# A change to a kernel

A Trainium2 kernel in Tile for eight cores. Each change is traced through the code before it is run; then its result is given, and at the end why.

## The reference

~~~python
import numpy as np
import jax
import jax.numpy as jnp
def _softmax(x, axis=-1):
    return jax.nn.softmax(x, axis=axis)
def _gelu(x):
    return jax.nn.gelu(x, approximate=True)
def _silu(x):
    return jax.nn.silu(x)
def _sigmoid(x):
    return jax.nn.sigmoid(x)
def _layernorm(x, axis=-1, eps=1e-05):
    m = jnp.mean(x, axis=axis, keepdims=True)
    v = jnp.var(x, axis=axis, keepdims=True)
    return (x - m) / jnp.sqrt(v + eps)
def _scatter_add(tgt, idx, src, axis=0):
    return tgt.at[idx].add(src)
def _segment_sum(src, seg, n):
    return jax.ops.segment_sum(src, seg, n)
kernel_name = 'mk_adaln_d1_jaxref_r8_a4953c'
def setup_float32(seed: int=0):
    np.random.seed(seed)
    _w = jnp.asarray
    def _L0_attn_setup():
        import jax, jax.numpy as jnp
        import numpy as np
        import math
        DIM_EMBD = 128
        N_HEADS = 16
        DIM_HEAD = DIM_EMBD // N_HEADS
        LAMBDA_INIT = 0.8
        EPS = 1e-05
        key = jax.random.key(0)
        ks = jax.random.split(key, 9)
        B, N = (2, 256)
        d2 = 2 * DIM_HEAD * N_HEADS
        xavier = lambda k, shp: jax.random.uniform(k, shp, jnp.float32, -1.0, 1.0) * math.sqrt(6.0 / (shp[0] + shp[1]))
        return {'X': jax.random.normal(ks[0], (B, N, DIM_EMBD), jnp.float32), 'W_q': xavier(ks[1], (d2, DIM_EMBD)), 'W_k': xavier(ks[2], (d2, DIM_EMBD)), 'W_v': xavier(ks[3], (d2, DIM_EMBD)), 'W_o': xavier(ks[4], (DIM_EMBD, d2)), 'lambda_q1': jax.random.normal(ks[5], (N_HEADS, DIM_HEAD), jnp.float32), 'lambda_k1': jax.random.normal(ks[6], (N_HEADS, DIM_HEAD), jnp.float32), 'lambda_q2': jax.random.normal(ks[7], (N_HEADS, DIM_HEAD), jnp.float32), 'lambda_k2': jax.random.normal(ks[8], (N_HEADS, DIM_HEAD), jnp.float32), 'rms_scale': jnp.ones((2 * DIM_HEAD,), jnp.float32)}
    _L0_attn_in = _L0_attn_setup()
    def _L0_ffn_setup():
        import jax, jax.numpy as jnp
        import numpy as np
        TOP_K = 2
        NUM_EXPERTS = 8
        B, T, H, F = (4, 256, 128, 512)
        key = jax.random.key(0)
        ks = jax.random.split(key, 6)
        s_in = 1.0 / np.sqrt(H)
        s_ff = 1.0 / np.sqrt(F)
        return {'x': jax.random.normal(ks[0], (B, T, H), dtype=jnp.float32), 'router_w': jax.random.normal(ks[1], (NUM_EXPERTS, H), dtype=jnp.float32) * s_in, 'router_b': jax.random.normal(ks[2], (NUM_EXPERTS,), dtype=jnp.float32) * 0.01, 'gate_w': jax.random.normal(ks[3], (NUM_EXPERTS, F, H), dtype=jnp.float32) * s_in, 'up_w': jax.random.normal(ks[4], (NUM_EXPERTS, F, H), dtype=jnp.float32) * s_in, 'down_w': jax.random.normal(ks[5], (NUM_EXPERTS, H, F), dtype=jnp.float32) * s_ff}
    _L0_ffn_in = _L0_ffn_setup()
    _L0_c = _w((lambda *s: np.random.randn(*s).astype(np.float32) * 0.05)(32, 128))
    _L0_wmod = _w((lambda *s: np.random.randn(*s).astype(np.float32) * 0.05)(128, 6 * 128) * 128 ** (-0.5))
    _d = {'L0_attn_X': _L0_attn_in['X'], 'L0_attn_W_q': _L0_attn_in['W_q'], 'L0_attn_W_k': _L0_attn_in['W_k'], 'L0_attn_W_v': _L0_attn_in['W_v'], 'L0_attn_W_o': _L0_attn_in['W_o'], 'L0_attn_lambda_q1': _L0_attn_in['lambda_q1'], 'L0_attn_lambda_k1': _L0_attn_in['lambda_k1'], 'L0_attn_lambda_q2': _L0_attn_in['lambda_q2'], 'L0_attn_lambda_k2': _L0_attn_in['lambda_k2'], 'L0_attn_rms_scale': _L0_attn_in['rms_scale'], 'L0_ffn_router_w': _L0_ffn_in['router_w'], 'L0_ffn_router_b': _L0_ffn_in['router_b'], 'L0_ffn_gate_w': _L0_ffn_in['gate_w'], 'L0_ffn_up_w': _L0_ffn_in['up_w'], 'L0_ffn_down_w': _L0_ffn_in['down_w'], 'L0_c': _L0_c, 'L0_wmod': _L0_wmod}
    _x0 = _d['L0_attn_X']
    _d['L0_attn_X'] = jax.random.normal(jax.random.fold_in(jax.random.key(0), 1), (32, 256, 128), dtype=_x0.dtype)
    del _x0
    return _d
def reference_float32(L0_attn_X, L0_attn_W_q, L0_attn_W_k, L0_attn_W_v, L0_attn_W_o, L0_attn_lambda_q1, L0_attn_lambda_k1, L0_attn_lambda_q2, L0_attn_lambda_k2, L0_attn_rms_scale, L0_ffn_router_w, L0_ffn_router_b, L0_ffn_gate_w, L0_ffn_up_w, L0_ffn_down_w, L0_c, L0_wmod):
    def _L0_attn_ref(X, W_q, W_k, W_v, W_o, lambda_q1, lambda_k1, lambda_q2, lambda_k2, rms_scale):
        import jax, jax.numpy as jnp
        import numpy as np
        import math
        DIM_EMBD = 128
        N_HEADS = 16
        DIM_HEAD = DIM_EMBD // N_HEADS
        LAMBDA_INIT = 0.8
        EPS = 1e-05
        B, N, _ = X.shape
        H, dh = (N_HEADS, DIM_HEAD)
        def split_heads(Y):
            return Y.reshape(B, N, H, 2 * dh).transpose(0, 2, 1, 3)
        Q = split_heads(X @ W_q.T)
        K = split_heads(X @ W_k.T)
        V = split_heads(X @ W_v.T)
        Q1, Q2 = (Q[..., :dh], Q[..., dh:])
        K1, K2 = (K[..., :dh], K[..., dh:])
        lam = jnp.exp(jnp.sum(lambda_q1 * lambda_k1, -1)) - jnp.exp(jnp.sum(lambda_q2 * lambda_k2, -1)) + LAMBDA_INIT
        lam = lam[None, :, None, None]
        scaling = 1.0 / math.sqrt(dh)
        causal = jnp.tril(jnp.ones((N, N), jnp.bool_))
        neg_inf = jnp.float32(-jnp.inf)
        A1 = jnp.einsum('bhqd,bhkd->bhqk', Q1, K1) * scaling
        A2 = jnp.einsum('bhqd,bhkd->bhqk', Q2, K2) * scaling
        A1 = jnp.where(causal, A1, neg_inf)
        A2 = jnp.where(causal, A2, neg_inf)
        attn = jax.nn.softmax(A1, -1) - lam * jax.nn.softmax(A2, -1)
        O = jnp.einsum('bhqk,bhkd->bhqd', attn, V)
        rms = jnp.sqrt(jnp.mean(O * O, -1, keepdims=True) + EPS)
        O = O / rms * rms_scale * (1.0 - LAMBDA_INIT)
        O = O.transpose(0, 2, 1, 3).reshape(B, N, H * 2 * dh)
        return O @ W_o.T
    def _L0_ffn_ref(x, router_w, router_b, gate_w, up_w, down_w):
        import jax, jax.numpy as jnp
        import numpy as np
        TOP_K = 2
        NUM_EXPERTS = 8
        B, T, H, F = (4, 256, 128, 512)
        logits = jnp.einsum('bth,eh->bte', x, router_w) + router_b
        topv, topi = jax.lax.top_k(logits, TOP_K)
        gates = jax.nn.softmax(topv, axis=-1)
        def body(acc, inputs):
            e, gw, uw, dw = inputs
            w = jnp.sum(gates * (topi == e), axis=-1)
            h = jax.nn.silu(jnp.einsum('bth,fh->btf', x, gw)) * jnp.einsum('bth,fh->btf', x, uw)
            y = jnp.einsum('btf,hf->bth', h, dw)
            return (acc + y * w[..., None], None)
        init = jnp.zeros_like(x)
        xs = (jnp.arange(NUM_EXPERTS), gate_w, up_w, down_w)
        out, _ = jax.lax.scan(body, init, xs)
        return out
    x = L0_attn_X
    mod = (_silu(L0_c) @ L0_wmod).reshape(L0_c.shape[0], 6, 1, -1)
    sa, ca, ga, sb, cb, gb = (mod[:, 0], mod[:, 1], mod[:, 2], mod[:, 3], mod[:, 4], mod[:, 5])
    ga = (2 * (ga >= 0) - 1) * jnp.maximum(jnp.abs(ga), 0.25)
    gb = (2 * (gb >= 0) - 1) * jnp.maximum(jnp.abs(gb), 0.25)
    h = _layernorm(x, axis=-1) * (1 + ca) + sa
    x = x + ga * _L0_attn_ref(h, L0_attn_W_q, L0_attn_W_k, L0_attn_W_v, L0_attn_W_o, L0_attn_lambda_q1, L0_attn_lambda_k1, L0_attn_lambda_q2, L0_attn_lambda_k2, L0_attn_rms_scale)
    h = _layernorm(x, axis=-1) * (1 + cb) + sb
    x = x + gb * _L0_ffn_ref(h, L0_ffn_router_w, L0_ffn_router_b, L0_ffn_gate_w, L0_ffn_up_w, L0_ffn_down_w)
    return x
_drawn_inputs = setup_float32
def setup_float32(seed=0):
    import zlib
    import numpy as np
    out = dict(_drawn_inputs(seed))
    spreads = {'L0_attn_rms_scale': (1.0, 0.6)}
    factors = {'L0_ffn_router_b': 22.641}
    for name, (base, spread) in spreads.items():
        noise = np.random.default_rng([zlib.crc32(name.encode()), seed]).standard_normal(out[name].shape)
        drawn = base * np.exp(spread * noise) if base else spread * noise
        out[name] = jnp.asarray(drawn.astype(out[name].dtype))
    for name, factor in factors.items():
        out[name] = (out[name] * factor).astype(out[name].dtype)
    return out
def setup_inputs():
    return {k: jnp.asarray(v).astype(jnp.bfloat16) for k, v in setup_float32(0).items()}
def reference(**inputs):
    out = reference_float32(**{k: v.astype(jnp.float32) for k, v in inputs.items()})
    return jax.tree.map(lambda v: v.astype(jnp.bfloat16), out)
~~~

## The kernel

This version passes the check below.

~~~python
import concourse.bass as bass
import concourse.tile as tile
from concourse import mybir
from concourse.masks import make_identity
F32 = mybir.dt.float32
BF16 = mybir.dt.bfloat16
ALU = mybir.AluOpType
AF = mybir.ActivationFunctionType
I32 = mybir.dt.int32
AX = mybir.AxisListType
def input_shard_spec():
    sh = ("core_a", "core_b", "hbm")
    return {
        "L0_attn_X": (sh, None, None),
        "L0_c": (sh, None),
    }
def kernel(tc, ins, outs):
    nc = tc.nc
    pe, dve, act, pool, sp = nc.tensor, nc.vector, nc.scalar, nc.gpsimd, nc.sync
    x_in = ins["L0_attn_X"]
    NT, NB, NE = 8, 4, 8
    with (
        tc.sbuf_pool(name="const", bufs=1) as cst,
        tc.sbuf_pool(name="work", bufs=2) as wk,
        tc.sbuf_pool(name="probs", bufs=2) as wp,
        tc.psum_pool(name="psc", bufs=2) as psc,
        tc.psum_pool(name="pac", bufs=1) as pac,
        tc.psum_pool(name="pgu", bufs=2) as pgu,
        tc.psum_pool(name="pms", bufs=1) as pms,
    ):
        def view(t, shape, dt):
            n = 1
            for d in shape[1:]:
                n *= d
            t = t[:] if dt == F32 else t[:].bitcast(dt)
            t = t[:shape[0], :n]
            if len(shape) == 3:
                t = t.rearrange("p (a b) -> p a b", b=shape[2])
            elif len(shape) == 4:
                t = t.rearrange("p (a b c) -> p a b c", b=shape[2], c=shape[3])
            return t
        def misc(shape, dt=F32):
            return view(pms.tile([128, 512], F32, name="ms", tag="ms"), shape, dt)
        def gbank(shape, dt=F32):
            return view(pgu.tile([128, 512], F32, name="gu", tag="gu"), shape, dt)
        def acbank(shape, dt=F32):
            return view(pac.tile([128, 512], F32, name="ac", tag="ac"), shape, dt)
        def sbank():
            return psc.tile([128, 2, 512], F32, name="sc", tag="sc")
        x_sb = cst.tile([128, NT, 128], BF16, name="x_sb")
        xv = x_in.rearrange("b (s p) d -> p (b s) d", p=128)
        wraw = cst.tile([128, 6, 128], BF16, name="wraw")
        c_sb = cst.tile([4, 128], BF16, name="c_sb")
        wmod = cst.tile([128, 768], BF16, name="wmod")
        def wload(eng, i, n):
            eng.dma_start(out=wraw[:, 2 * i:2 * i + 2, :], in_=ins[n].rearrange("(a p) d -> p a d", p=128))
        act.dma_start(out=c_sb[:], in_=ins["L0_c"][:, :])
        sp.dma_start(out=x_sb[:, 0:2, :], in_=xv[:, 0:2, :])
        act.dma_start(out=wmod[:], in_=ins["L0_wmod"][:, :])
        wload(sp, 1, "L0_attn_W_k")
        wload(sp, 0, "L0_attn_W_q")
        wload(sp, 2, "L0_attn_W_v")
        sp.dma_start(out=x_sb[:, 2:8, :], in_=xv[:, 2:8, :])
        lam_raw = cst.tile([128, 4, 128], BF16, name="lam_raw")
        for i, n in enumerate(["lambda_q1", "lambda_k1", "lambda_q2", "lambda_k2"]):
            sp.dma_start(out=lam_raw[:, i, :], in_=ins["L0_attn_" + n].rearrange("h d -> (h d)").partition_broadcast(128))
        wo_raw = cst.tile([128, 256], BF16, name="wo_raw")
        sp.dma_start(out=wo_raw[:], in_=ins["L0_attn_W_o"][:, :])
        rms_bc = cst.tile([128, 16], BF16, name="rms_bc")
        sp.dma_start(out=rms_bc[:], in_=ins["L0_attn_rms_scale"][:].partition_broadcast(128))
        rb_bc = cst.tile([128, 8], BF16, name="rb_bc")
        sp.dma_start(out=rb_bc[:], in_=ins["L0_ffn_router_b"][:].partition_broadcast(128))
        rw_raw = cst.tile([8, 128], BF16, name="rw_raw")
        sp.dma_start(out=rw_raw[:], in_=ins["L0_ffn_router_w"][:, :])
        guT = wp.tile([128, 2, 2, 4, 512], BF16, name="guT", tag="pb1")
        dT = wp.tile([128, 4, 2, 512], BF16, name="dT", tag="pb0")
        sp.dma_start_transpose(out=dT[:].rearrange("p c e f -> p c (e f)"), in_=ins["L0_ffn_down_w"].rearrange("e h f -> (e h) f"))
        for j, n in enumerate(("gate", "up")):
            sp.dma_start_transpose(out=guT[:, j].rearrange("p e r f -> p (e r f)").unsqueeze(1),
                                   in_=ins["L0_ffn_%s_w" % n].rearrange("e f h -> (e f) h"))
        act.preload_act_table_set("natural_log_exp_and_others")
        guW = cst.tile([128, 2, 2, 4, 512], BF16, name="guW")
        dW = cst.tile([128, 8, 4, 128], BF16, name="dW")
        ident = cst.tile([128, 128], BF16, name="ident")
        make_identity(nc, ident[:])
        epsb = cst.tile([128, 1], F32, name="epsb")
        dve.memset(epsb[:], 1e-5)
        maskq = cst.tile([128, 12], F32, name="maskq")
        dve.tensor_reduce(out=maskq[:], in_=ident[:, 1:97].rearrange("p (j d) -> p j d", d=8), axis=AX.X, op=ALU.add)
        onec = cst.tile([128, 1], F32, name="onec")
        dve.tensor_copy(out=onec[:], in_=ident[:, 0:1])
        pk4 = cst.tile([128, 32, 4], BF16, name="pk4")
        for i in range(4):
            dve.memset(pk4[:, :, i], float(16 ** i))
        pool.affine_select(out=pk4[:], in_=pk4[:], pattern=[[-4, 32], [-1, 4]], compare_op=ALU.is_equal, fill=0.0,
                           base=127, channel_multiplier=-1)
        pack = cst.tile([128, 32], BF16, name="pack")
        with nc.allow_low_precision(reason="one non-zero power of two per sum"):
            dve.tensor_reduce(out=pack[:], in_=pk4[:], axis=AX.X, op=ALU.add)
        tagc = cst.tile([128, 1], F32, name="tagc")
        for b2 in range(4):
            dve.memset(tagc[32 * b2:32 * b2 + 32, :], float(8 * (b2 % 2) * 0x1111))
        onesh = cst.tile([128, 3, 128], BF16, name="onesh")
        dve.memset(onesh[:, 0], 1.0)
        dve.memset(onesh[:, 1:3], 0.0)
        dve.memset(onesh[:, 1, 0:64], 1.0)
        dve.memset(onesh[:, 2, 64:128], 1.0)
        xlh = [cst.tile([128, 2, 2, 128], BF16, name="xlh%d" % i) for i in range(2)]
        for xx in xlh:
            dve.memset(xx[:], 0.0)
        bd16 = cst.tile([128, 16], F32, name="bd16")
        dve.tensor_reduce(out=bd16[:], in_=ident[:].rearrange("p (j d) -> p j d", d=8), axis=AX.X, op=ALU.add)
        bd = cst.tile([128, 128], BF16, name="bd")
        dve.tensor_copy(out=bd[:].rearrange("p (j d) -> p j d", d=8), in_=bd16[:].unsqueeze(2).to_broadcast([128, 16, 8]))
        ones = cst.tile([128, 128], BF16, name="ones")
        dve.memset(ones[:], 1.0)
        hn = cst.tile([128, 1], F32, name="hn")
        flag = cst.tile([1, 1], I32, name="flag")
        wT = cst.tile([128, 2, 256], BF16, name="wT")
        wqa = cst.tile([128, 3, 128], BF16, name="wqa")
        wka = cst.tile([128, 3, 128], BF16, name="wka")
        dve.memset(wka[:], 0.0)
        dve.memset(wqa[:], 0.0)
        wvT = cst.tile([128, 256], BF16, name="wvT")
        va = cst.tile([128, NT, 16, 17], BF16, name="va")
        pool.memset(va[:, :, :, 16], 1.0)
        mv1 = cst.tile([128, NT, 2], F32, name="mv1")
        rs1 = cst.tile([128, NT], F32, name="rs1")
        hT = cst.tile([128, NT * 128], BF16, name="hT")
        modT = cst.tile([128, 6, 4], F32, name="modT")
        def rstd_of(eng, out, var, scale=1.0):
            n = out.shape[-1]
            v = wk.tile([128, 32], F32, name="nv", tag="nv")[:, :n]
            y = wk.tile([128, 32], F32, name="ny", tag="ny")[:, :n]
            a = wk.tile([128, 32], F32, name="na", tag="na")[:, :n]
            eng.tensor_scalar(out=v, in0=var, scalar1=scale, scalar2=1e-5, op0=ALU.mult, op1=ALU.add)
            eng.tensor_scalar(out=y.bitcast(I32), in0=v.bitcast(I32), scalar1=-0.5, scalar2=1597463007.0, op0=ALU.mult, op1=ALU.add)
            for it in range(2):
                eng.tensor_tensor(out=a, in0=y, in1=y, op=ALU.mult)
                eng.scalar_tensor_tensor(out=a, in0=a, scalar=-0.5, in1=v, op0=ALU.mult, op1=ALU.mult)
                eng.scalar_tensor_tensor(out=out if it == 1 else y, in0=a, scalar=1.5, in1=y, op0=ALU.add, op1=ALU.mult)
        def ln1_stats(t0, t1, mv=None, rs=None):
            own = mv is None
            if own:
                mv, rs = mv1[:, t0:t1], rs1[:, t0:t1]
            for t in range(t0, t1):
                st = wk.tile([128, 6], F32, name="st", tag="st")
                dve.bn_stats(out=st[:], in_=x_sb[:, t, :])
                dve.bn_aggr(out=mv[:, t - t0, :], in_=st[:])
            if t0:
                rstd_of(dve, rs, mv[:, :, 1])
            else:
                act.activation(out=rs, in_=mv[:, :, 1], func=AF.Ln, bias=epsb[:])
                act.activation(out=rs, in_=rs, func=AF.Exp, scale=-0.5)
        xh1 = {}
        def ln1_xh(b):
            xh1[b] = wk.tile([128, 2, 128], BF16, name="xha", tag="xha")
            for k in range(2):
                t = 2 * b + k
                dve.tensor_scalar(out=xh1[b][:, k, :], in0=x_sb[:, t, :], scalar1=mv1[:, t, 0:1], scalar2=rs1[:, t:t + 1],
                                  op0=ALU.subtract, op1=ALU.mult)
        def ln1_hT(b):
            pt = (misc if b == 0 else gbank)([128, 2, 128], BF16)
            for k in range(2):
                pe.transpose(pt[:, k, :], xh1[b][:, k, :], ident[:])
            dve.tensor_scalar(out=hT[:, b * 256:(b + 1) * 256], in0=pt[:].rearrange("p a d -> p (a d)"),
                              scalar1=modT[:, 1, b:b + 1], scalar2=modT[:, 0, b:b + 1], op0=ALU.mult, op1=ALU.add)
        pt = misc([128, 4], BF16)
        pe.transpose(pt, c_sb[:], ident[0:4, 0:4])
        cT = cst.tile([128, 4], F32, name="cT")
        dve.tensor_copy(out=cT[:], in_=pt)
        ec = cst.tile([128, 4], F32, name="ec")
        act.activation(out=ec[:], in_=cT[:], func=AF.Exp, scale=-1.0)
        dve.tensor_scalar(out=ec[:], in0=ec[:], scalar1=1.0, scalar2=None, op0=ALU.add)
        dve.reciprocal(out=ec[:], in_=ec[:])
        scT = cst.tile([128, 4], BF16, name="scT")
        dve.tensor_tensor(out=scT[:], in0=ec[:], in1=cT[:], op=ALU.mult)
        ln1_stats(0, 2)
        ln1_xh(0)
        def load_w(i):
            pt = gbank([128, 256], BF16)
            for a in range(2):
                pe.transpose(pt[:, a * 128:(a + 1) * 128], wraw[:, 2 * i + a, :], ident[:])
            if i < 2:
                dst = (wqa, wka)[i]
                act.copy(out=dst[:, 0:2, 1:97], in_=pt[:, 0:192].rearrange("p (c r) -> p c r", r=96))
                dve.tensor_copy(out=dst[:, 2, 1:65], in_=pt[:, 192:256])
                act.copy(out=wT[:, i], in_=pt[:])
            else:
                dve.tensor_copy(out=wvT[:], in_=pt[:])
        load_w(1)
        load_w(0)
        pm = misc([128, 6, 4])
        for j in range(6):
            pe.matmul(pm[:, j, :], lhsT=wmod[:, j * 128:(j + 1) * 128], rhs=scT[:], start=True, stop=True)
        dve.tensor_copy(out=modT[:], in_=pm[:])
        modr = cst.tile([128, 2, 4], F32, name="modr")
        dve.tensor_copy(out=modr[:], in_=pm[:, 0:2, :])
        for j in (1, 4):
            dve.tensor_scalar(out=modT[:, j, :], in0=modT[:, j, :], scalar1=1.0, scalar2=None, op0=ALU.add)
        ln1_hT(0)
        kn = cst.tile([128, 3, NT * 128], BF16, name="kn")
        qz = [cst.tile([128, 32, 256], BF16, name="qz%d" % i) for i in range(2)]
        pool.memset(qz[1][:].rearrange("p a b -> p (a b)").bitcast(F32), 0.0)
        last_q = [None]
        qst = {}
        last_slot = [None]
        def qk(b, c):
            ts = slice(256 * b, 256 * b + 256)
            pk = gbank([128, 2, 256])
            pe.matmul(pk[:, 0], lhsT=wka[:, c], rhs=hT[:, ts], start=True, stop=True)
            pe.matmul(pk[:, 1], lhsT=wqa[:, c], rhs=hT[:, ts], start=True, stop=True)
            act.activation(out=kn[:, c, ts], in_=pk[:, 0], func=AF.Identity, bias=onec[:])
            if c == 0:
                qst[b] = wk.tile([128, 3, 256], BF16, name="qs", tag="qs", bufs=3)
            dve.tensor_copy(out=qst[b][:, c], in_=pk[:, 1])
        def q_slots(b):
            q, z = qst[b], qz[b % 2]
            for j in range(12):
                r = slice(1 + 8 * j, 9 + 8 * j)
                n = 3 if j < 8 else 2
                last_slot[0] = sp.dma_start(out=z[r, j:j + 12 * (n - 1) + 1:12, :], in_=q[r, 0:n, :])
        def q_slots0(c):
            q, z = qst[0], qz[0]
            for j in range(12 if c < 2 else 8):
                o, i = z[:, 12 * c + j], q[:, c]
                if j == 7:
                    pool.tensor_scalar(out=o, in0=i, scalar1=maskq[:, j:j + 1], scalar2=None, op0=ALU.mult)
                elif j in (2, 5, 10):
                    act.activation(out=o, in_=i, func=AF.Copy, scale=maskq[:, j:j + 1])
                else:
                    last_q[0] = dve.tensor_scalar(out=o, in0=i, scalar1=maskq[:, j:j + 1], scalar2=None, op0=ALU.mult)
        def vproj(t):
            pv = gbank([128, 256])
            pe.matmul(pv[:], lhsT=hT[:, t * 128:(t + 1) * 128], rhs=wvT[:], start=True, stop=True)
            act.copy(out=va[:, t, :, 0:16], in_=pv[:].rearrange("p (h d) -> p h d", d=16))
        x2 = cst.tile([128, NT, 128], F32, name="x2")
        y_sb = cst.tile([128, NT, 128], BF16, name="y_sb")
        of_all = {}
        ss_all = cst.tile([128, NB, 2, 16], F32, name="ss_all")
        sm_scale = 1.0 / (8.0 ** 0.5)
        probs = {}
        last_s = [None]
        last_mask = [None]
        last_pe = [None]
        def scores(b, qt):
            shape = [128, 32, 128] if qt == 0 else [128, 2, 32, 128]
            pb = wp.tile(shape, BF16, name="pb%d" % qt, tag="pb%d" % qt)
            probs[b, qt] = pb
            z = qz[b % 2]
            q0 = b * 256
            n = 4 if qt else 8
            for o in range(0, 32, n):
                ps = sbank()
                for a in range(2):
                    oa, kb = (o, a) if qt else (o + 4 * a, 0)
                    c = oa // 12
                    last_pe[0] = pe.matmul(ps[:, a, :].rearrange("p (n q) -> p n q", q=128), lhsT=kn[:, c, q0 + 128 * kb:q0 + 128 * kb + 128],
                              rhs=z[:, oa:oa + 4, 128 * qt:128 * qt + 128], start=True, stop=True)
                if qt:
                    dst, dg = pb[:, :, o:o + 4, :], pb[:, 1, o:o + 4, :]
                else:
                    dst = dg = pb[:, o:o + 8, :]
                last_s[0] = act.activation(out=dst.rearrange("p k n q -> p k (n q)") if qt else dst.rearrange("p (a n) q -> p a (n q)", a=2),
                               in_=ps[:], func=AF.Exp, scale=sm_scale)
                last_mask[0] = pool.affine_select(out=dg, in_=dg, pattern=[[0, n], [1, 128]], compare_op=ALU.is_ge,
                                   fill=0.0, base=0, channel_multiplier=-1)
                yield
        def av(b, qt):
            pb = probs[b, qt]
            rc = wk.tile([128, 2, 16], F32, name="rc", tag="rc")
            o1 = wk.tile([128, 2, 16, 16], F32, name="o1", tag="o1")
            for i in range(2):
                ac = view(pac.tile([128, 512], F32, name="ac", tag="ac"), [128, 16, 17], F32)
                for h in range(16):
                    for kb in range(1 + qt):
                        p = pb[:, kb, 2 * h + i, :] if qt else pb[:, 2 * h + i, :]
                        pe.matmul(ac[:, h, :], lhsT=p, rhs=va[:, 2 * b + kb, h, :], start=(kb == 0), stop=(kb == qt))
                dve.reciprocal(out=rc[:, i], in_=ac[:, :, 16])
                if i == 1:
                    dve.tensor_tensor(out=rc[:, 1], in0=rc[:, 1], in1=consts[1][:], op=ALU.mult)
                dve.tensor_tensor(out=o1[:, i], in0=ac[:, :, 0:16], in1=rc[:, i].unsqueeze(2).to_broadcast([128, 16, 16]), op=ALU.mult)
                yield
            if qt == 0:
                of_all[b] = wk.tile([128, 2, 16, 16], F32, name="of", tag="of")
            of = of_all[b][:, qt]
            pool.tensor_tensor(out=of, in0=o1[:, 0], in1=o1[:, 1], op=ALU.add)
            sq = wk.tile([128, 16, 16], F32, name="sq", tag="sq")
            pool.tensor_tensor(out=sq[:], in0=of, in1=of, op=ALU.mult)
            dve.tensor_reduce(out=ss_all[:, b, qt], in_=sq[:], axis=AX.X, op=ALU.add)
            yield
        consts = []
        routed = {}
        def post(b, qs):
            n, q0 = len(qs), qs[0]
            qsl = slice(q0, q0 + n)
            ss = ss_all[:, b, qsl].rearrange("p t h -> p (t h)")
            rstd_of(dve, ss, ss, 1.0 / 16)
            ob = wk.tile([128, n, 16, 16], BF16, name="ob", tag="ob%d" % n)
            dve.tensor_tensor(out=ob[:], in0=of_all[b][:, qsl], in1=ss_all[:, b, qsl].unsqueeze(3).to_broadcast([128, n, 16, 16]), op=ALU.mult)
            obf = ob[:].rearrange("p t h d -> p (t h d)")
            yield
            pt = misc([128, 2 * n, 128], BF16)
            for a in range(2 * n):
                pe.transpose(pt[:, a, :], obf[:, a * 128:(a + 1) * 128], ident[:])
            oT = wk.tile([128, 2 * n, 128], BF16, name="oT", tag="oT%d" % n)
            (act.copy if b == NB - 1 else dve.tensor_copy)(out=oT[:], in_=pt)
            yield
            pa = misc([128, n, 128])
            for k in range(n):
                for a in range(2):
                    pe.matmul(pa[:, k, :], lhsT=oT[:, 2 * k + a, :], rhs=consts[2][:, b, a, :], start=(a == 0), stop=False)
                pe.matmul(pa[:, k, :], lhsT=ident[:], rhs=x_sb[:, 2 * b + q0 + k, :], start=False, stop=True)
            act.copy(out=x2[:, 2 * b + q0:2 * b + q0 + n, :], in_=pa)
            mv = wk.tile([128, n, 2], F32, name="mv", tag="mv%d" % n)
            for k in range(n):
                st = wk.tile([128, 6], F32, name="st", tag="st")
                dve.bn_stats(out=st[:], in_=pa[:, k, :])
                dve.bn_aggr(out=mv[:, k, :], in_=st[:])
            rs = wk.tile([128, n], F32, name="rs", tag="rs%d" % n)
            rstd_of(dve, rs[:], mv[:, :, 1])
            yield
            xh = wk.tile([128, n, 128], BF16, name="xh", tag="xh%d" % n)
            pt = misc([128, n, 128], BF16)
            for k in range(n):
                dve.tensor_scalar(out=xh[:, k, :], in0=x2[:, 2 * b + q0 + k, :], scalar1=mv[:, k, 0:1], scalar2=rs[:, k:k + 1],
                                  op0=ALU.subtract, op1=ALU.mult)
                pe.transpose(pt[:, k, :], xh[:, k, :], ident[:])
            xl = consts[7][b % 2]
            for m in range(2):
                r = slice(64 * m, 64 * m + 64)
                if b == NB - 1 and m:
                    act.activation(out=xl[r, qsl, m, :], in_=pt[r], func=AF.Identity, scale=modT[r, 4, b:b + 1],
                                   bias=modT[r, 3, b:b + 1])
                else:
                    dve.tensor_scalar(out=xl[r, qsl, m, :], in0=pt[r], scalar1=modT[r, 4, b:b + 1],
                                      scalar2=modT[r, 3, b:b + 1], op0=ALU.mult, op1=ALU.add)
            yield
            pr = misc([128, n, 8])
            for k in range(n):
                for m in range(2):
                    pe.matmul(pr[:, k, :], lhsT=xl[:, q0 + k, m, :], rhs=consts[3][:], start=(m == 0), stop=(m == 1))
            lg = wk.tile([128, n, 8], F32, name="lg", tag="lg%d" % n)
            dve.tensor_tensor(out=lg[:], in0=pr[:], in1=rb_bc[:].unsqueeze(1).to_broadcast([128, n, 8]), op=ALU.add)
            mx = wk.tile([128, n, 8], F32, name="mx", tag="mx%d" % n)
            ix = wk.tile([128, n, 8], mybir.dt.uint32, name="ix", tag="ix%d" % n)
            for k in range(n):
                dve.max(out=mx[:, k, :], in_=lg[:, k, :])
                dve.max_index(out=ix[:, k, :], in_max=mx[:, k, :], in_values=lg[:, k, :])
            eb = wk.tile([128, n, 2], F32, name="eb", tag="eb%d" % n)
            dve.tensor_copy(out=eb[:], in_=ix[:, :, 0:2])
            rt = wk.tile([128, n, 2, 32], BF16, name="rt", tag="rt%d" % n)
            dve.tensor_tensor(out=rt[:], in0=consts[4][:].unsqueeze(1).unsqueeze(1).to_broadcast([128, n, 2, 32]),
                              in1=eb[:].unsqueeze(3).to_broadcast([128, n, 2, 32]), op=ALU.mult)
            yield
            ptg = misc([128, 3, n, 32])
            pe.matmul(ptg[:, 0], lhsT=consts[6][:, 0], rhs=rt[:, :, 0, :], start=True, stop=True)
            pe.matmul(ptg[:, 1], lhsT=consts[6][:, 0], rhs=rt[:, :, 1, :], start=True, stop=True)
            for j in range(2):
                pe.matmul(ptg[:, 2], lhsT=consts[6][:, 1 + j], rhs=rt[:, :, j, :], start=(j == 0), stop=(j == 1))
            tags = wk.tile([128, 3, n, 32], mybir.dt.uint16, name="tags", tag="tags%d" % n, bufs=3)
            dve.tensor_scalar(out=tags[:], in0=ptg[:], scalar1=consts[5][:], scalar2=None, op0=ALU.add)
            gw = wk.tile([128, n, 2], F32, name="gw", tag="gw%d" % n, bufs=3)
            ed = wk.tile([128, n], F32, name="ed", tag="ed%d" % n)
            dve.tensor_tensor(out=ed[:], in0=mx[:, :, 0], in1=mx[:, :, 1], op=ALU.subtract)
            act.activation(out=ed[:], in_=ed[:], func=AF.Tanh, scale=0.5)
            hs = 0.5 if b >= LAST else 0.25
            for k in range(2):
                dve.tensor_scalar(out=gw[:, :, k], in0=ed[:], scalar1=(1 - 2 * k) * hs, scalar2=hs, op0=ALU.mult, op1=ALU.add)
            for k in range(n):
                routed[b, q0 + k] = xl, tags[:, :, k, :], gw[:, k, :]
            yield
        LAST = 2
        def ffn(b, q):
            xl, tags, gw = routed[b, q]
            hh = wk.tile([128, 8, 2, 64], BF16, name="hh", tag="hh")
            if b >= LAST:
                for k in range(2):
                    gu = sbank()
                    for j in range(2):
                        for m in range(2):
                            pe.matmul_sparse(gu[:, j, :], lhsT=xl[:, q, m, :], tags=tags[:, k, :], rhs=guW[:, m, j],
                                             start=(m == 0), stop=(m == 1))
                    eg = wk.tile([128, 256], F32, name="eg", tag="eg")[:].bitcast(BF16)
                    act.activation(out=eg, in_=gu[:, 0, :], func=AF.Silu)
                    dve.scalar_tensor_tensor(out=hh[:, :, k, :], in0=eg.rearrange("p (m f) -> p m f", f=64),
                                             scalar=gw[:, k:k + 1], in1=gu[:, 1, :].rearrange("p (m f) -> p m f", f=64),
                                             op0=ALU.mult, op1=ALU.mult)
                    yield
                yield from down(b, q, hh, tags)
                return
            for k in range(2):
                for hf in range(2):
                    fs = slice(256 * hf, 256 * hf + 256)
                    gu = gbank([128, 2, 256])
                    for j in range(2):
                        for m in range(2):
                            pe.matmul_sparse(gu[:, j, :], lhsT=xl[:, q, m, :], tags=tags[:, k, :], rhs=guW[:, m, j, :, fs],
                                             start=(m == 0), stop=(m == 1))
                    eg = wk.tile([128, 256], F32, name="eg", tag="eg")
                    act.activation(out=eg[:], in_=gu[:, 0, :], func=AF.Tanh, scale=0.5)
                    sg = wk.tile([128, 256], F32, name="sg", tag="sg")
                    dve.scalar_tensor_tensor(out=sg[:], in0=eg[:], scalar=1.0, in1=gu[:, 0, :], op0=ALU.add, op1=ALU.mult)
                    dve.scalar_tensor_tensor(out=hh[:, 4 * hf:4 * hf + 4, k, :], in0=sg[:].rearrange("p (m f) -> p m f", f=64),
                                             scalar=gw[:, k:k + 1], in1=gu[:, 1, :].rearrange("p (m f) -> p m f", f=64),
                                             op0=ALU.mult, op1=ALU.mult)
                    yield
            yield from down(b, q, hh, tags)
        def behind(g):
            while True:
                with tc.issue_after(last_s[0].ins), tc.issue_after(last_pe[0].ins):
                    try:
                        next(g)
                    except StopIteration:
                        return
                yield
        def down(b, q, hh, tags):
            t = 2 * b + q
            hT2 = wk.tile([128, 8, 128], BF16, name="hT2", tag="hT2")
            bank = gbank if b < LAST else acbank
            ph = bank([128, 8, 128], BF16)
            for m in range(8):
                pe.transpose(ph[:, m, :], hh[:, m].rearrange("p a b -> p (a b)"), ident[:])
            act.copy(out=hT2[:, 0:4, :], in_=ph[:, 0:4, :])
            dve.tensor_copy(out=hT2[:, 4:8, :], in_=ph[:, 4:8, :])
            yield
            py = bank([128, 128])
            for m in range(8):
                pe.matmul_sparse(py[:], lhsT=hT2[:, m, :], tags=tags[:, 2, :], rhs=dW[:, m], start=(m == 0), stop=(m == 7))
            tf = wk.tile([128, 128], F32, name="tf", tag="tf")
            dve.tensor_tensor(out=tf[:], in0=py[:], in1=consts[0][:, 1, b, :], op=ALU.mult)
            pool.tensor_tensor(out=y_sb[:, t, :], in0=tf[:], in1=x2[:, t, :], op=ALU.add)
            yield
        def qkv_units(b):
            ln1_xh(b)
            ln1_hT(b)
            yield
            for c in range(3):
                qk(b, c)
                yield
                if c < 2:
                    vproj(2 * b + c)
                    yield
        def weave(front, n_front, back, n_back, start=0):
            done = 0
            for i in range(n_front):
                next(front, None)
                want = n_back * max(0, i + 1 - start) // (n_front - start)
                while done < want:
                    next(back, None)
                    done += 1
            for _ in front:
                pass
            for _ in back:
                pass
        def modulation_bound():
            ms = wk.tile([128, 2, 4], BF16, name="ms", tag="msq", bufs=1)
            dve.tensor_tensor(out=ms[:], in0=modr[:], in1=modr[:], op=ALU.mult)
            pt = misc([128, 2, 4])
            pe.matmul(pt, lhsT=ones[:], rhs=ms[:], start=True, stop=True)
            mm = wk.tile([128, 2], F32, name="mm", tag="mm", bufs=1)
            dve.tensor_reduce(out=mm[:], in_=pt, axis=AX.X, op=ALU.max)
            dve.tensor_scalar(out=hn[:], in0=mm[:, 1:2], scalar1=2856.0, scalar2=142.8, op0=ALU.mult, op1=ALU.add)
            dve.scalar_tensor_tensor(out=hn[:], in0=mm[:, 0:1], scalar=17.0, in1=hn[:], op0=ALU.mult, op1=ALU.add)
            dve.tensor_tensor(out=hn[:], in0=hn[:], in1=hn[:], op=ALU.mult)
            dve.tensor_tensor(out=hn[:], in0=hn[:], in1=hn[:], op=ALU.mult)
        def score_bound():
            pg = sbank()
            for i in range(2):
                for a in range(2):
                    r = wT[:, i, 128 * a:128 * a + 128]
                    pe.matmul(pg[:, i, 128 * a:128 * a + 128], lhsT=r, rhs=r, start=True, stop=True)
            g = wk.tile([128, 4, 128], BF16, name="gram", tag="gram", bufs=1)
            for i in range(2):
                dve.tensor_tensor(out=g[:, 2 * i:2 * i + 2], in0=pg[:, i, 0:256].rearrange("p (a r) -> p a r", r=128),
                                  in1=bd[:].unsqueeze(1).to_broadcast([128, 2, 128]), op=ALU.mult)
            pn = sbank()
            sq = wk.tile([128, 2, 128], BF16, name="gsq", tag="gsq", bufs=1)
            rw = wk.tile([128, 2], F32, name="rw", tag="rw", bufs=1)
            for a in range(2):
                pe.matmul(pn[:, 0, 128 * a:128 * a + 128], lhsT=g[:, a], rhs=g[:, 2 + a], start=True, stop=True)
            for a in range(2):
                act.activation(out=sq[:, a], in_=pn[:, 0, 128 * a:128 * a + 128], func=AF.Square, accum_out=rw[:, a:a + 1])
            rwb = wk.tile([128, 2], BF16, name="rwb", tag="rwb", bufs=1)
            dve.tensor_copy(out=rwb[:], in_=rw[:])
            pe.matmul(pn[:, 1, 0:2], lhsT=bd[:], rhs=rwb[:], start=True, stop=True)
            un = wk.tile([128, 2], BF16, name="un", tag="un", bufs=1)
            dve.tensor_scalar(out=un[:], in0=pn[:, 1, 0:2], scalar1=hn[:], scalar2=2.025e9, op0=ALU.mult, op1=ALU.is_ge)
            pe.matmul(pn[0:1, 1, 2:4], lhsT=ones[:, 0:1], rhs=un[:], start=True, stop=True)
            with nc.allow_low_precision(reason="sum of small integers"):
                return dve.tensor_reduce(out=flag[:], in_=pn[0:1, 1, 2:4], axis=AX.X, op=ALU.add)
        def row_max():
            z = qz[1]
            for b in range(NB):
                if b == 0:
                    qb, kb_ = qst[0], kn[:, :, 0:256]
                else:
                    mvb = gtile([128, 2, 2], F32, "mvb")
                    rsb = gtile([128, 2], F32, "rsb")
                    ln1_stats(2 * b, 2 * b + 2, mvb[:], rsb[:])
                    xb = wk.tile([128, 2, 128], BF16, name="xha", tag="xha")
                    for k in range(2):
                        dve.tensor_scalar(out=xb[:, k, :], in0=x_sb[:, 2 * b + k, :], scalar1=mvb[:, k, 0:1], scalar2=rsb[:, k:k + 1],
                                          op0=ALU.subtract, op1=ALU.mult)
                    hb = wk.tile([128, 2, 128], BF16, name="xha", tag="xha")[:].rearrange("p a d -> p (a d)")
                    pt = misc([128, 2, 128], BF16)
                    for k in range(2):
                        pe.transpose(pt[:, k, :], xb[:, k, :], ident[:])
                    dve.tensor_scalar(out=hb, in0=pt[:].rearrange("p a d -> p (a d)"), scalar1=modT[:, 1, b:b + 1],
                                      scalar2=modT[:, 0, b:b + 1], op0=ALU.mult, op1=ALU.add)
                    qb, kt = [wk.tile([128, 3, 256], BF16, name="qs", tag="qs", bufs=3) for _ in range(2)]
                    for c in range(3):
                        pk = gbank([128, 2, 256])
                        pe.matmul(pk[:, 0], lhsT=wka[:, c], rhs=hb, start=True, stop=True)
                        pe.matmul(pk[:, 1], lhsT=wqa[:, c], rhs=hb, start=True, stop=True)
                        dve.tensor_copy(out=kt[:, c], in_=pk[:, 0])
                        dve.tensor_copy(out=qb[:, c], in_=pk[:, 1])
                    kb_ = kt[:]
                q0 = b * 256
                for c in range(3):
                    n = 12 if c < 2 else 8
                    dve.tensor_tensor(out=z[:, 12 * c:12 * c + n, :], in0=qb[:, c].unsqueeze(1).to_broadcast([128, n, 256]),
                                      in1=maskq[:, 0:n].unsqueeze(2).to_broadcast([128, n, 256]), op=ALU.mult)
                for qt in range(2):
                    mrow = gtile([128, 32], F32, "mrow")
                    for o in range(0, 32, 4):
                        ps = sbank()[:].rearrange("p a (n k) -> p a n k", k=128)
                        for k in range(4):
                            for kb in range(1 + qt):
                                pe.matmul(ps[:, kb, k], lhsT=z[:, o + k, 128 * qt:128 * qt + 128],
                                          rhs=kb_[:, o // 12, 128 * kb:128 * kb + 128], start=True, stop=True)
                        dve.tensor_tensor(out=ps[:, qt], in0=ps[:, qt], in1=cmask[:].unsqueeze(1).to_broadcast([128, 4, 128]), op=ALU.add)
                        if qt:
                            dve.tensor_reduce(out=mrow[:, o:o + 4], in_=ps.rearrange("p a n k -> p n a k"), axis=AX.XY, op=ALU.max)
                        else:
                            dve.tensor_reduce(out=mrow[:, o:o + 4], in_=ps[:, 0], axis=AX.X, op=ALU.max)
                    mneg = gtile([128, 32], BF16, "mneg")
                    dve.tensor_scalar(out=mneg[:], in0=mrow[:], scalar1=-1.0, scalar2=None, op0=ALU.mult)
                    if b == 0:
                        for o in range(0, 32, 4):
                            pr = misc([1, 4, 128])
                            for k in range(4):
                                pe.matmul(pr[:, k], lhsT=mneg[:, o + k:o + k + 1], rhs=ident[:], start=True, stop=True)
                            dve.tensor_copy(out=qz[0][0:1, o:o + 4, 128 * qt:128 * qt + 128], in_=pr)
                        continue
                    pt = misc([32, 128], BF16)
                    pe.transpose(pt, mneg[:], ident[:])
                    dve.tensor_copy(out=nm[:, q0 + 128 * qt:q0 + 128 * qt + 128], in_=pt)
        def max_row(b):
            sp.dma_start(out=qz[b % 2][0:1, :, :], in_=nm_d[:, 256 * b:256 * b + 256].unsqueeze(0))
        def late_constants():
            scTb = cst.tile([128, 4, 128], BF16, name="scTb")
            dve.tensor_copy(out=scTb[:], in_=scT[:].unsqueeze(2).to_broadcast([128, 4, 128]))
            gbc = cst.tile([128, 2, 4, 128], F32, name="gbc")
            for gi, j in ((0, 2), (1, 5)):
                pgv = misc([128, 4, 128])
                for b in range(4):
                    pe.matmul(pgv[:, b, :], lhsT=scTb[:, b, :], rhs=wmod[:, j * 128:(j + 1) * 128], start=True, stop=True)
                ta = wk.tile([128, 2, 16, 16], F32, name="o1", tag="o1")[:].rearrange("p a b c -> p (a b c)").rearrange("p (b d) -> p b d", d=128)
                tb = wk.tile([128, 2, 16, 16], F32, name="o1", tag="o1")[:].rearrange("p a b c -> p (a b c)").rearrange("p (b d) -> p b d", d=128)
                act.activation(out=ta, in_=pgv, func=AF.Abs, scale=2.0)
                dve.tensor_scalar(out=tb, in0=pgv, scalar1=0.0, scalar2=0.5, op0=ALU.is_ge, op1=ALU.subtract)
                dve.scalar_tensor_tensor(out=gbc[:, gi], in0=ta, scalar=0.5, in1=tb, op0=ALU.max, op1=ALU.mult)
            lp = cst.tile([128, 2, 16, 8], F32, name="lp")
            lrv = lam_raw[:].rearrange("p (i k) (h d) -> p i k h d", k=2, d=8)
            dve.tensor_tensor(out=lp[:], in0=lrv[:, :, 0], in1=lrv[:, :, 1], op=ALU.mult)
            ls = cst.tile([128, 2, 16], F32, name="ls")
            dve.tensor_reduce(out=ls[:], in_=lp[:], axis=AX.X, op=ALU.add)
            le = cst.tile([128, 2, 16], F32, name="le")
            act.activation(out=le[:], in_=ls[:], func=AF.Exp)
            nlam = cst.tile([128, 16], F32, name="nlam")
            dve.scalar_tensor_tensor(out=nlam[:], in0=le[:, 1], scalar=-0.8, in1=le[:, 0], op0=ALU.add, op1=ALU.subtract)
            rms2 = cst.tile([128, 16], F32, name="rms2")
            dve.tensor_scalar(out=rms2[:], in0=rms_bc[:], scalar1=0.2, scalar2=None, op0=ALU.mult)
            wo_s = cst.tile([128, 16, 16], BF16, name="wo_s")
            dve.tensor_tensor(out=wo_s[:], in0=wo_raw[:].rearrange("p (h d) -> p h d", d=16),
                              in1=rms2[:].unsqueeze(1).to_broadcast([128, 16, 16]), op=ALU.mult)
            woT = cst.tile([128, NB, 2, 128], BF16, name="woT")
            pt = misc([128, 2, 128], BF16)
            wo_f = wo_s[:].rearrange("p h d -> p (h d)")
            for a in range(2):
                pe.transpose(pt[:, a, :], wo_f[:, a * 128:(a + 1) * 128], ident[:])
            for b in range(NB):
                dve.tensor_tensor(out=woT[:, b], in0=pt[:], in1=gbc[:, 0, b, :].unsqueeze(1).to_broadcast([128, 2, 128]), op=ALU.mult)
            pt = misc([128, 8], BF16)
            pe.transpose(pt[:], rw_raw[:], ident[0:8, 0:8])
            rwT = cst.tile([128, 8], BF16, name="rwT")
            dve.tensor_copy(out=rwT[:], in_=pt[:])
            return gbc, nlam, woT, rwT, pack, tagc, onesh, xlh
        def late():
            consts.extend(late_constants())
            yield
        def one(f, *a):
            f(*a)
            yield
        def permute_weights(first, last):
            for k in range(first, last):
                b2, eh, m = k // 4, k // 2 % 2, k % 2
                dp = slice(64 * b2 + 32 * eh, 64 * b2 + 32 * eh + 32)
                spn = slice(64 * m + 32 * b2, 64 * m + 32 * b2 + 32)
                dwv = dW[dp].rearrange("p (c m) r h -> p c m (r h)", m=2)
                sp.dma_start(out=dwv[:, :, m, :], in_=dT[spn, :, eh, :])
                sp.dma_start(out=guW[dp, m].rearrange("p j r f -> p j (r f)"), in_=guT[spn, :, eh].rearrange("p j r f -> p j (r f)"))
        def permute_rest():
            with tc.issue_after(last_slot[0].ins):
                permute_weights(3, 8)
        def startup():
            ln1_stats(2, 4)
            load_w(2)
            yield
            vproj(0)
            vproj(1)
            yield
            ln1_stats(4, 8)
            yield
        def urgent(g):
            while True:
                with tc.high_priority():
                    try:
                        next(g)
                    except StopIteration:
                        return
                yield
        ov = outs[0].rearrange("(r b) (s p) d -> p r b s d", r=8, p=128)
        sent = [0]
        def gather(b, qs):
            n, q0 = len(qs), qs[0]
            every = cst.tile([128, 8, n * 128], BF16, name="every%d" % sent[0])
            sent[0] += 1
            mine = y_sb[:, 2 * b + q0:2 * b + q0 + n, :].rearrange("p t d -> p (t d)")
            with (
                tc.issue_after(last_s[0].ins),
                tc.collective(replica_groups=[list(range(8))], shared_outs=[every[:]], sems=1) as cc,
            ):
                (recv,) = cc.sems
                inc = cc.remote_dma_broadcast_einops(every[:], mine, remote_sem=recv, repeat="R p f -> S p R f")
                cc.wait_inc(recv, inc, acquire=[every[:]])
            for k in range(n):
                sp.dma_start(out=ov[:, :, b, q0 + k, :], in_=every[:, :, k * 128:(k + 1) * 128])
            yield
        nm = cst.tile([32, NT * 128], BF16, name="nm")
        pool.memset(nm[:], 0.0)
        nm_d = nc.dram_tensor("nm_d", [32, NT * 128], BF16)
        cmask = cst.tile([128, 128], BF16, name="cmask")
        pool.memset(cmask[:], 0.0)
        pool.affine_select(out=cmask[:], in_=cmask[:], pattern=[[-1, 128]], compare_op=ALU.is_ge, fill=-3.0e38,
                           base=0, channel_multiplier=1)
        def gtile(shape, dt, name):
            return wk.tile(shape, dt, name=name, tag=name, bufs=1)
        modulation_bound()
        score_bound()
        for c in range(3):
            qk(0, c)
            q_slots0(c)
        unsafe = nc.values_load(flag[:], engines=[mybir.EngineType.PE, mybir.EngineType.DVE], min_val=0, max_val=256)
        with tc.If(unsafe > 0):
            row_max()
        T = 17.0
        plan = []
        def at(gen, *times):
            plan.append((gen, list(times)))
        def spread(t0, dt, n):
            return [t0 + dt * k for k in range(n)]
        at(startup(), 0.1, 3.0, 3.5)
        at(late(), 5.0)
        for b in range(1, NB):
            at(qkv_units(b), *spread((0.2, 7.0, 12.0)[b - 1], (0.5, 0.8, 0.8)[b - 1], 6))
        at(one(q_slots, 1), 6.1)
        at(one(max_row, 1), 6.1)
        at(one(lambda: sp.dma_start(out=nm_d[:, :], in_=nm[:])), 0.01)
        at(one(permute_weights, 0, 3), 0.05)
        at(one(permute_rest), 6.2)
        at(one(lambda: tc.hold_ready_signals([list(range(8))], last_mask[0].ins)), 16.0)
        for b in range(2, NB):
            at(one(q_slots, b), (b - 1) * T + 0.01)
            at(one(max_row, b), (b - 1) * T + 0.01)
        POST = (0.0, 2.6, 4.2, 7.4, 9.4, 11.6)
        for b in range(NB):
            sb = b * T
            dt = T / 12
            at(scores(b, 0), *spread(sb, dt, 4))
            at(scores(b, 1), *spread(sb + 4 * dt, dt, 8))
            at(behind(av(b, 0)), *spread(sb + 4 * dt + 2.0, 1.5, 3))
            at(behind(av(b, 1)), *spread(sb + T + 0.5, 1.5, 3))
            if b < NB - 1:
                p0 = sb + T + 5.5
                at(urgent(post(b, (0, 1))), *[p0 + x for x in POST])
                f0 = p0 + 13.0
                ft = (f0, f0 + 4.0) if b < LAST else (f0 + 3.0, f0 + 4.0)
            else:
                ft = []
                for q, p0 in ((0, sb + 4 * dt + 6.5), (1, sb + T + 3.6)):
                    at(urgent(post(b, (q,))), *[p0 + (0.8, 0.5)[q] * x for x in POST])
                ft = [sb + T + 6.0, sb + T + 12.0]
            if b < NB - 1:
                at(one(lambda b=b: list(gather(b, (0, 1)))), ft[1] + 7.0)
            else:
                for q in range(2):
                    at(gather(b, (q,)), ft[q] + 7.0)
            for q in range(2):
                at(behind(ffn(b, q)), *(spread(ft[q], 1.0, 4) + [ft[q] + 5.0, ft[q] + 6.0]))
        events = sorted((t, i) for i, (_, times) in enumerate(plan) for t in times)
        with tc.block(schedule_with_timeline_sim=True):
            for _, i in events:
                next(plan[i][0], None)
            for gen, _ in plan:
                for _ in gen:
                    pass
~~~

## The check

Each version is built for the chip and then run in the instruction-level simulator with its race detector on. The run must end, and the outputs must be finite and agree with the reference within bounds. A version can fail by a data race, a semaphore race, a deadlock, NaN or inf, wrong values, a read of memory that it has not written, or a refusal by the build. The simulator fills memory that was never written with NaN and refuses most reads of bytes that still belong to an earlier tile. Tile gives a tile its slot at its first write; tiles of one tag take their slots in the order in which the code first writes them, while other ready work may be reordered; a deadlock over slots is found when the kernel is built.

## Change 1, to the kernel above

~~~diff
--- before.py
+++ after.py
@@ -370,7 +370,7 @@
             for k in range(n):
                 routed[b, q0 + k] = xl, tags[:, :, k, :], gw[:, k, :]
             yield
-        LAST = 2
+        LAST = 1
         def ffn(b, q):
             xl, tags, gw = routed[b, q]
             hh = wk.tile([128, 8, 2, 64], BF16, name="hh", tag="hh")
@@ -686,7 +686,7 @@
                 p0 = sb + T + 5.5
                 at(urgent(post(b, (0, 1))), *[p0 + x for x in POST])
                 f0 = p0 + 13.0
-                ft = (f0, f0 + 4.0) if b < LAST else (f0 + 3.0, f0 + 4.0)
+                ft = (f0, f0 + 4.0) if b < LAST else (68.6 + 3.9 * (b - 1), 69.4 + 4.1 * (b - 1))
             else:
                 ft = []
                 for q, p0 in ((0, sb + 4 * dt + 6.5), (1, sb + T + 3.6)):
~~~

### Trace

1. The diff by hunk.
   - Hunk 1: `LAST = 1`. Batch 1 changes `hs` in `post` from 0.25 to 0.5. In `ffn` it leaves the `gbank` Tanh path for the `sbank` Silu path, and in `down` it moves from tag "gu" to tag "ac".
   - Hunk 2: for 1 <= b < 3, `ft` becomes `(68.6 + 3.9*(b-1), 69.4 + 4.1*(b-1))`. It moves ffn(1,·) and gather(1) in the emission order. No shape changes.

2. Scale of batch 1. The Silu path forms silu(g)·gw·u, with gw summing to 1 when hs = 0.5. The Tanh path forms (1+tanh(g/2))·g·gw·u = 2·silu(g)·gw·u, which needs hs = 0.25. `hs = 0.5 if b >= LAST else 0.25` and `if b >= LAST:` read the same LAST, assigned before any generator runs. This closes.

3. New times. For b=1, ft = (68.6, 69.4). For b=2, ft = (72.5, 73.5); the old values were p0 = 56.5, f0 = 69.5, so (72.5, 73.5), unchanged. For b=0, p0 = 22.5, f0 = 35.5, ft = (35.5, 39.5), unchanged. Batch 1 formerly had p0 = 39.5 and ft = (52.5, 56.5), so it moves about 16 later.

4. Steps of the moved generators. `behind` makes one `next(g)` per event. ffn(1,0) emits k=0 at 68.6, k=1 at 69.6, the first half of `down` at 70.6 and the second at 71.6. ffn(1,1) does so at 69.4, 70.4, 71.4 and 72.4. Gather(1) is at 76.4, after both, so `y_sb` is written before it is sent.

5. Slots of "ac" (bufs=1). av(3,1) opens banks at 68.5 and 70.0; then come ph(1,0) at 70.6, ph(1,1) at 71.4, py(1,0) at 71.6 and py(1,1) at 72.4. Each ph is released by its two copies into `hT2`, which has two slots. hT2(1,0) is read by py(1,0), which needs only ph(1,1) gone; ph(1,1) writes the second hT2 slot. No cycle.

6. Slots of "sc" and "hh". The last scores event is 51 + 5.67 + 7·1.417 = 66.6, before 68.6, so ffn(1) takes `sbank` after all scores. hh(1,0) and hh(1,1) fill two slots and are read out at 70.6 and 71.4, before hh(2,0) is written at 72.5. Tags `tags2` and `gw2` have bufs=3 for the three two-tile posts (b = 0, 1, 2), while b=3 uses `tags1` and `gw1`, so the routing of batch 1 survives its longer life.

7. `xl` lives longer too. `xl = consts[7][b % 2]` is one of two fixed `xlh` tiles from the bufs=1 pool, not a rotated tile. Batches 1 and 3 share xlh[1]. Does post(3) write it before ffn(1) has emitted its last read?
   - For b=3, q=0, p0 = 51 + 4·17/12 + 6.5 = 63.167. The POST factors times 0.8 give offsets 0, 2.08, 3.36, 5.92, 7.52 and 9.28.
   - The steps of `post` end at its yields: ob; oT; x2 and rs; then xh and the writes of `xl[r, qsl, m, :]`. That fourth step falls at 63.167 + 5.92 = 69.087, with qsl = slice(0, 1).
   - ffn(1,0) reads `lhsT=xl[:, q, m, :]` with q=0 at 68.6 (k=0) and again at 69.6 (k=1).
   - So the emission order is: read k=0 at 68.6, overwrite at 69.087, read k=1 at 69.6.

8. Could the dependency tracking save the second read? Dependencies follow the order of the code. The overwrite waits for the k=0 matmuls, and the k=1 matmuls then wait for the overwrite. All of it is ordered, so there is no race, and the bytes are written and finite. The k=1 matmuls take batch 3's activations with batch 1's tags and gate weights. No line rewrites xlh[1] with batch 1's data.

9. The other half. post(3,(1,)) has p0 = 71.6 and writes xl[:, 1] at 71.6 + 0.5·7.4 = 75.3, while ffn(1,1) reads it last at 70.4. Safe. xlh[0] is shared by b=0 (last read near 42.5) and b=2 (written at 63.9). Safe.

10. Size. For batch 1, tile q=0, on every core, the second expert's term is computed from unrelated tokens: 128 of each core's 1024 tokens. The second gate is often some 0.3, the expert output is of order 0.5, and |gb| is at least 0.25, so errors are several hundredths per element, well over bf16 rounding. The exact bounds are not printed.

11. Forecast: steps 5 and 6 find no deadlock and step 8 no race. The overwrite of step 7 is fixed by the emission order on every schedule, so the run should end with finite but wrong values in batch 1's first tile. What remains open is only whether the bounds are loose enough to let it by.

Verdict before the run: it gives wrong values (chance of passing: 6 in 100).

### Result

The version gave wrong values.

~~~text
AssertionError: relative error 2.903279e-02 > 2e-2
assert 0.029032794707318028 < 0.02
~~~

## Trying a fix

Step 7 found this fault: post(3,(0,)) overwrites xlh[1] at 69.087, between the two reads by ffn(1,0) at 68.6 and 69.6. The result's 0.029032794707318028 against 0.02 is the finite wrong output that step 8 predicts. One repair is to place both reads before the overwrite.

~~~diff
--- before.py
+++ after.py
@@ -687,5 +687,5 @@
                 at(urgent(post(b, (0, 1))), *[p0 + x for x in POST])
                 f0 = p0 + 13.0
-                ft = (f0, f0 + 4.0) if b < LAST else (68.6 + 3.9 * (b - 1), 69.4 + 4.1 * (b - 1))
+                ft = (f0, f0 + 4.0) if b < LAST else (67.8 + 4.7 * (b - 1), 69.4 + 4.1 * (b - 1))
             else:
                 ft = []
~~~

The reads come at 67.8 and 68.8, before 69.087 and after the last scores event at 66.6; tracking then makes the overwrite wait. Batch 2 stays at 72.5 and 73.5. The new order puts ph(1,0), at 69.8, between the two "ac" banks of av(3,1); each is released by its own readers, so no cycle appears. No space is added, where a third xlh tile would cost 1024 bytes per partition. A hidden numeric fault is the remaining, small risk. Chance of passing: 92 in 100.

The patched version passed the check.

The run confirms that placing both reads before the overwrite brings the output within bounds; it was not run on a chip. The patch cures the fault with no added space; the overwrite now waits for both reads instead of only the first. It gives up 0.8 of the delay of batch 1's first tile and keeps `LAST = 1`. The order now rests on a margin of 69.087 − 68.8 = 0.287. Another place to mend is `xlh`: a third tile indexed by `b % 3` would part batches 1 and 3, if space allows, which was not run.

## Why change 1 failed

The deciding rule comes from Tile: dependencies follow the order in which the code emits the accesses, so a read emitted after an overwrite waits for it and takes the new data. Before the change, the old times (52.5, 56.5) put batch 1's last reads of its shared tile well before batch 3's write.

A chip would run the same ordered program and compute the same wrong terms.

The trace in hindsight. The forecast was right, for the right cause. Steps 7 and 8 decided it, and the patched version, which moves only the first tile's start, passed.

One side figure is false. Step 3 says batch 1 "moves about 16 later": tile 0 moves 68.6 − 52.5 = 16.1, but tile 1 moves 69.4 − 56.5 = 12.9. Nothing rested on it.

Step 10's "several hundredths per element" and its gate sizes were a guess with the bounds unprinted. The result settles the open doubt: the error exceeds the bound. The pass showed no second fault.

To carry over. When a change moves a consumer later in the emission order, check every fixed tile it reads that is written again later, here one shared by index parity, and compare each of its reads, not just the first, with the next write of the same bytes.
